# A change to a kernel

A Trainium2 kernel in raw Bass. Each change is traced through the code before it is run; then its result is given, and at the end why.

## The inputs

From the reference program:

~~~python
kernel_name = 'mk_sandwich_d2_jaxref_r4_8460d9'
~~~

The reference program's inputs, by name, type and shape:

~~~text
L0_attn_tokens: float32 [2, 1024, 512]
L0_attn_Wqg: float32 [512, 3072]
L0_attn_Wkv: float32 [512, 3072]
L0_attn_Wo: float32 [2048, 512]
L0_attn_ls_iaw: float32 [16]
L0_attn_ls_hws: float32 [16]
L0_ffn_gate_up_packed: int32 [2816, 64]
L0_ffn_gate_up_scales: float16 [4, 2816]
L0_ffn_down_packed: int32 [512, 176]
L0_ffn_down_scales: float16 [11, 512]
L1_attn_Wq: float32 [512, 512]
L1_attn_Wk: float32 [128, 512]
L1_attn_Wv: float32 [128, 512]
L1_attn_Wo: float32 [512, 512]
L1_ffn_gate_w: float32 [1408, 512]
L1_ffn_up_w: float32 [1408, 512]
L1_ffn_down_w: float32 [512, 1408]
L1_ffn_gate_s: float32 [1408]
L1_ffn_up_s: float32 [1408]
L1_ffn_down_s: float32 [512]
~~~

## The kernel

This version passes the check below. Parts that the changes do not touch are left out, as marked.

~~~python
import math
from collections import namedtuple
from contextlib import ExitStack
import concourse.bass as bass
from concourse import mybir
F32 = mybir.dt.float32
F32R = mybir.dt.float32r
BF16 = mybir.dt.bfloat16
F16 = mybir.dt.float16
I32 = mybir.dt.int32
ALU = mybir.AluOpType
ACT = mybir.ActivationFunctionType
AX = mybir.AxisListType
P = 128
B, N, D = 2, 1024, 512
NT = N // P
KD = D // P
H0, DK, DV = 16, 64, 128
HW = DK + DV
INTER = 1408
KI = INTER // P
G1, GS1, HD1 = 8, 4, 16
C1 = D + 2 * G1 * HD1
LN_EPS, RMS_EPS, NORM_EPS = 1e-5, 1e-6, 1e-12
# ... lines 25 to 30 stand in the diff
    def __enter__(self):
        return self
# ... lines 33 to 38 left out
    def part(self, name):
        p = Stage(self.nc, name)
        p.ctx, p.sems = self.ctx, self.sems
        return p
    def sb(self, name, shape, dt=F32):
        return self.ctx.enter_context(self.nc.sbuf_tensor(f"{self.name}_{name}", shape, dt))
    def ps(self, name, shape=(P, 512), dt=F32):
        return self.ctx.enter_context(self.nc.psum_tensor(f"{self.name}_{name}", list(shape), dt))
    def sem(self, name):
        s = self.ctx.enter_context(self.nc.semaphore(f"{self.name}_{name}"))
        self.sems.append(s)
        return s
class Region:
    def __init__(self, nc, base, tag, lo=0):
        self.nc, self.base, self.tag, self.at = nc, base, tag, lo
    def sb(self, name, shape, dt=F32):
        t = self.nc.alloc_sbuf_tensor_at(f"{self.tag}_{name}", shape, dt, offset=self.base + 4 * self.at)
        self.at += math.prod(shape[1:]) * {F32: 4, F32R: 4, I32: 4, F16: 2}[dt] // 4
        return t
# ... lines 58 to 60 left out
    def tensor(self, pe, t):
        pass
    def scalar(self, act, t):
        pass
    def vector(self, dve, t):
        pass
class Chain:
    def __init__(self, eng, sem):
        self.eng, self.sem, self.count, self.base = eng, sem, 0, 0
# ... lines 70 to 81 left out
    for _ in range(3):
        link(dve.scalar_tensor_tensor(out=tmp, in0=y, scalar=-0.5, in1=x, op0=ALU.mult, op1=ALU.mult))
        link(dve.tensor_tensor(tmp, tmp, y, ALU.mult))
        link(dve.scalar_tensor_tensor(out=y, in0=tmp, scalar=1.5, in1=y, op0=ALU.add, op1=ALU.mult))
# ... lines 86 to 93 left out
    for scale in COLUMN_SCALES:
        link(dve.scalar_tensor_tensor(out=tmp, in0=x, scalar=y, in1=y, op0=ALU.mult, op1=ALU.mult))
        link(dve.scalar_tensor_tensor(out=y, in0=tmp, scalar=-3 * scale * scale, in1=y, op0=ALU.add, op1=ALU.mult))
# ... lines 97 to 100 left out
    s_fill, s_ident, s_scal, s_e, s_fillm = (st.sem(n) for n in ("fill", "ident", "scal", "e", "fillm"))
# ... lines 102 to 104 left out
        def _(sp):
            for j, name in enumerate(("ls_iaw", "ls_hws")):
                sp.dma_start(raw[:, j, :], K[name].rearrange("(o h) -> o h", o=1).to_broadcast([P, H0])).then_inc(s_scal, 16)
# ... lines 108 to 120 left out
        def _(act):
            act.wait_ge(s_scal, 32)
            act.activation(K["scal"][:, 0:2, :], raw[:], ACT.Exp).then_inc(s_e, 1)
# ... lines 124 to 126 left out
            dve.tensor_copy(K["ident_r"][:], K["ident"][:])
            dve.tensor_copy(K["ident_b"][:], K["ident"][:])
# ... lines 129 to 135 left out
    SLOTS = 6
    def __init__(self, st, mem, tr_ps, K, x_in, prefetch=()):
        self.K, self.x_in, self.prefetch, self.tr_ps = K, x_in, prefetch, tr_ps
# ... lines 139 to 141 left out
        self.spare = st.sb("spare", [P, 1])
        self.s_load = [st.sem(f"load{t}") for t in range(NT)]
        self.s_stat, self.s_hat, self.s_tr, self.s_dve = st.sem("stat"), st.sem("hat"), st.sem("tr"), st.sem("dve")
        self.s_xt_hi, self.s_xt_lo, self.s_prefetch = st.sem("xt_hi"), st.sem("xt_lo"), st.sem("prefetch")
# ... lines 146 to 151 left out
        for dst, source in self.prefetch:
# ... lines 153 to 157 left out
        link = Chain(dve, self.s_dve)
        link.body(self.links)
        tiles = range(half * NT // 2, (half + 1) * NT // 2)
        cols = slice(half * NT // 2, (half + 1) * NT // 2)
# ... lines 162 to 191 left out
        xT, dst = self.K["xT"], slice(t * P, (t + 1) * P)
# ... lines 193 to 195 left out
def enter_first(nc, st, K, x_in, prefetch):
    e = EnterTokens(st, st, [st.ps(f"tr{i}") for i in range(2)], K, x_in, prefetch)
    with nc.Block() as block:
        @block.sync
        def _(sp):
            for t in range(4):
                e.load(sp, t)
            e.fetch(sp)
            for t in range(4, NT):
                e.load(sp, t)
            e.fetched(sp)
        @block.tensor
        def _(pe):
            for t in range(NT):
                e.transposes(pe, t)
        @block.scalar
        def _(act):
            e.hat(act, 0)
            e.hat(act, 1)
            for t in range(NT):
                e.xt_hi(act, t)
                if t + 2 < NT:
                    e.hat(act, t + 2)
        @block.vector
        def _(dve):
            e.moments(dve, 0)
            e.xt_lo(dve, 0)
            e.xt_lo(dve, 1)
# ... lines 224 to 230 stand in the diff
    ident, xT = K["ident"], K["xT"]
    if bufs:
        lhs, x_sb, new_sb, hat_sb, u_sb = bufs
# ... lines 234 to 241 left out
    order = [(t, c) for t in range(NT) for c in range(CH)]
    if between:
        order = [(t, c) for t in range(2) for c in range(CH - 1)] + [(t, CH - 1) for t in range(2)] + order[2 * CH:]
# ... lines 245 to 247 left out
    spare = st.sb("spare", [P, 1])
    stats, mv = st.sb("stats", [P, 2, 6]), st.sb("mv", [P, 2, 2])
    sm = [st.sb(f"sm{i}", [P, 4, 2]) for i in range(2)]
    s_load, s_store = [st.sem("load0"), st.sem("load1")], [st.sem("store0"), st.sem("store1")]
    s_u, s_new, s_stat, s_hat, s_tr = st.sem("u"), st.sem("new"), st.sem("stat"), st.sem("hat"), st.sem("tr")
    s_lhs_hi, s_lhs_lo, s_mm = st.sem("lhs_hi"), st.sem("lhs_lo"), st.sem("mm")
    s_xt_hi, s_xt_lo, s_dve = st.sem("xt_hi"), st.sem("xt_lo"), st.sem("dve")
# ... lines 255 to 363 left out
    def vector(dve):
        link = Chain(dve, s_dve)
# ... lines 366 to 393 left out
        for t in range(NT):
# ... lines 395 to 428 left out
            dve.scalar_tensor_tensor(out=u_sb[p][:], in0=y, scalar=rstd[:, 0:1], in1=x_sb[p][:], op0=ALU.mult, op1=ALU.add).then_inc(s_u, 1)
# ... lines 430 to 438 left out
            xt_lo(NT - 2)
        extra.vector(dve, NT)
# ... lines 441 to 447 stand in the diff
            (w_raw[:, :, DK + HW:2 * HW], wq[:, :, bass.ds(n * HW + DK, DV)]),
            (w_raw[:, :, DK:DK + HW], wk[:, :, bass.ds(n * HW, HW)]))
def layer0_heads(nc, st, mem, K, Wqg, Wkv, fill_ps, sim_ps, agg_ps, wo, out0):
    ident, ident_r, xT, scal, oT = K["ident"], K["ident_r"], K["xT"], K["scal"], K["oT"]
    HALF = NT // 2
# ... lines 453 to 478 left out
    s_fill, s_free = st.sem("fill"), st.sem("free")
# ... lines 480 to 483 left out
    s_hc, s_dve = st.sem("hc"), st.sem("dve")
# ... lines 485 to 636 left out
        def sums_out(n):
            act.wait_ge(s_core, NT * n + NT + 2)
            act.activation(agg[:], agg_ps[:], ACT.Copy).then_inc(s_agg, 1)
            act.wait_ge(s_agg, n + 2)
            act.activation(osc[:], agg[:], ACT.Square).then_inc(s_asq, 1)
# ... lines 642 to 718 left out
        link = Chain(dve, s_dve)
# ... lines 720 to 835 left out
    def __init__(self, st, w, src, kc, cols, bufs=4, mem=None):
        self.w, self.src, self.kc, self.BUFS = w, src, kc, bufs
        self.raw = [(mem or st).sb(f"wraw{i}", [P, cols]) for i in range(bufs)]
        self.s_raw = [st.sem(f"sw_raw{i}") for i in range(bufs)]
        self.s_hi, self.s_lo = st.sem("sw_hi"), st.sem("sw_lo")
# ... lines 841 to 870 left out
        self.val = {"gu": mem.sb("val_gu", [P, KD, 2, P])}
# ... lines 872 to 891 left out
        scale = self.sc_gu[:] if which == "gu" else self.sc_down[:]
# ... lines 893 to 899 left out
        self.down = down_t.rearrange("(k p) o -> k p o", p=P)
# ... lines 901 to 909 left out
        for dst, source in gate_up_tile(raw, self.gate, self.up, i):
# ... lines 911 to 913 left out
class GateUp:
    ITEMS = [(0, 0), (1, 0), (0, 1), (1, 1)] + [(i, c) for i in range(2, KI) for c in range(2)]
    def __init__(self, st, mem, K, W, gu_ps, hT, wd, x_ready=None, sil_mem=None, flip=0):
        self.W, self.xT, self.hT, self.wd, self.gu_ps, self.x_ready = W, K["xT"], hT, wd, gu_ps, x_ready
# ... lines 918 to 922 left out
            W.val["down"] = mem.sb("val_down", [P, D])
# ... lines 924 to 926 left out
        self.s_mm, self.s_sil, self.s_h, self.s_dve = (st.sem(x) for x in ("mm", "sil", "h", "dve"))
# ... lines 928 to 939 left out
    def sync(self, sp, begun=0):
# ... lines 941 to 963 left out
    def tensor(self, pe, begun=0):
        for n in range(begun, len(self.ITEMS)):
            self.item(pe, n)
# ... lines 967 to 1017 left out
        link = Chain(dve, self.s_dve)
        link.body(self.links)
        for before in ("gu", "down"):
# ... lines 1021 to 1071 left out
    def h_ready(self, eng, t, c):
        eng.wait_ge(self.s_h, self.ITEMS.index((KI - 1, 0 if t < NT // 2 else 1)) + 1)
# ... lines 1074 to 1082 stand in the diff
        self.x_ready(pe, t)
        for a, (lo, up) in enumerate(((0, D), (D, C1))):
            if t >= 2:
                pe.wait_ge((self.s_q, self.s_kv)[a], t - 1)
            for k in range(KD):
                if t == 0 and a == 0:
                    self.weights.ready(pe, k)
                for x, y in PAIRS:
                    mm = pe.matmul(self.ps[t % 2][a][:, 0:up - lo], self.xT[x][:, k, t * P:(t + 1) * P], self.w[y][:, k, lo:up],
                                   start=(k == 0 and (x, y) == PAIRS[0]), stop=(k == KD - 1 and (x, y) == PAIRS[-1]))
# ... lines 1093 to 1128 stand in the diff
        self.gu, self.first, self.second, self.free = gu, first, second, free
    def sync(self, sp, t):
        if t == self.first - 2:
# ... lines 1132 to 1137 left out
    def tensor(self, pe, t):
        if t == NT - 1:
            self.gu.item(pe, 0)
        if t == NT:
            self.gu.item(pe, 1, (0,))
        if t == NT + 1:
            self.gu.item(pe, 1, (1,))
    def scalar(self, act, t):
        if t == self.first:
            self.gu.hi_gu(act, 0)
        if t == self.second:
            self.gu.hi_gu(act, 1)
        if t == NT - 1:
            self.gu.silu(act, 0)
# ... lines 1152 to 1161 left out
    def __init__(self, st, hi, raw, lo, src):
        self.w, self.raw, self.src = (hi, lo), raw, src
        self.s_raw, self.s_hi, self.s_lo = [st.sem(f"wo_raw{i}") for i in range(H0)], st.sem("wo_hi"), st.sem("wo_lo")
# ... lines 1165 to 1174 left out
class EnterAhead(Extra):
    def __init__(self, e):
        self.e = e
# ... lines 1178 to 1186 left out
    def tensor(self, pe, t):
        for i in {2: (0, 1), 3: (2, 3), 6: (4, 5), 7: (6, 7)}.get(t, ()):
            self.e.transposes(pe, i)
    def scalar(self, act, t):
        for i in {2: (0, 1), 3: (2, 3), 6: (4, 5), 7: (6, 7)}.get(t, ()):
            self.e.xt_hi(act, i)
        for i in {1: (0, 1), 2: (2, 3), 5: (4, 5), 6: (6, 7)}.get(t, ()):
            self.e.hat(act, i)
    def vector(self, dve, t):
        for i in {2: (0, 1), 3: (2, 3), 6: (4, 5), 7: (6, 7)}.get(t, ()):
            self.e.xt_lo(dve, i)
        if t == 0:
# ... lines 1199 to 1230 stand in the diff
            used = min(512, (i + 1) * P - lo)
            P1.append((i, lo, max(used, 256), used))
    P2 = []
    for h in range(2):
        for k in range(4 * h + 4):
            first = max(0, k * P - h * 512)
            P2.append((h, k, min(first, 256), first))
    SLOTS, NP1 = len(P2), len(P1)
    ORDER = [(s, 0) for s in range(LAG)]
# ... lines 1240 to 1243 left out
    STEPS = len(ORDER)
    LAST = [ORDER.index((s, 1)) for s in range(SLOTS)]
    assert STEPS == PAIR * NP1
    def weigh_at(n):
        return [s for s in range(SLOTS) if LAST[s] + 3 == n]
    def fills(g):
        out = [(3, "m", g, 1, 0), (5, "m", g, 1, 1)] if g >= 0 else []
        if g >= 1:
# ... lines 1252 to 1261 stand in the diff
        AT[x[1] == "o"] += 1
# ... lines 1263 to 1479 stand in the diff
        self.w, self.weights, self.y_ps, self.tr_ps, self.u, self.gu = w, weights, y_ps, tr_ps, x_sb, gu
        self.new = [st.sb(f"new{i}", [P, D]) for i in range(2)]
        self.spare = st.sb("spare", [P, 1])
# ... lines 1483 to 1485 left out
        self.s_load, self.s_store = [st.sem(f"load{t}") for t in range(NT)], [st.sem(f"store{p}") for p in range(2)]
        self.s_ctr, self.s_chi, self.s_clo, self.s_mm = (st.sem(x) for x in ("ctr", "chi", "clo", "mm"))
        self.s_u, self.s_new, self.s_stat, self.s_hat = (st.sem(x) for x in ("u", "new", "stat", "hat"))
        self.s_tr, self.s_xt_hi, self.s_xt_lo, self.s_dve = (st.sem(x) for x in ("tr", "xt_hi", "xt_lo", "dve"))
# ... lines 1490 to 1585 left out
        link = Chain(dve, self.s_dve)
# ... lines 1587 to 1647 left out
def program(nc, T, out, stages=99):
    ctx = ExitStack()
    with ctx:
        def sb(name, shape, dt=F32):
            return ctx.enter_context(nc.sbuf_tensor(name, shape, dt))
        K = {"ident": sb("ident", [P, P]), "ident_r": sb("ident_r", [P, P], F32R), "ident_b": sb("ident_b", [P, P], BF16),
             "mask_q": sb("mask_q", [P, P], BF16), "mask_k": sb("mask_k", [P, P], BF16), "scal": sb("scal", [P, 3, H0]),
             "ls_iaw": T["ls_iaw"], "ls_hws": T["ls_hws"],
             "xT": [sb("xT_hi", [P, KD, N], F32R), sb("xT_lo", [P, KD, N], F32R)]}
        sb("tokens", [P, H0 * N])
        X = nc.sbuf_base - 4 * H0 * N
# ... lines 1659 to 1666 stand in the diff
        x0, x4 = (x.rearrange("b (t p) d -> b t p d", p=P) for x in (T["tokens"], out))
        def tile_of(x, b):
            return lambda t: x[b, t]
        for b in range(B):
            tag = "ab"[b]
            first_head = head_weights(K["w_raw"], T["Wqg"], T["Wkv"], 0)
            if b == 0:
                with Stage(nc, "ina") as st:
# ... lines 1675 to 1680 stand in the diff
                y_ps = [sim_ps[0][:, i * D:(i + 1) * D] for i in range(2)]
                tr_ps = [sim_ps[1][:, i * D:(i + 1) * D] for i in range(2)]
                gu_ps = [[x[:] for x in fill_ps], [agg_ps[:, i * NT // 2:(i + 1) * NT // 2, :].rearrange("p t d -> p (t d)") for i in range(2)]]
                st.sb("other", [P, OTHER])
                Y = nc.sbuf_base - 4 * OTHER
                def at(lo, part, base=Y):
                    return Region(nc, base, part + tag, lo)
# ... lines 1688 to 1702 left out
                W = Fp4Weights(gu_st, low, T["gu_words"], T["gu_scales"], T["down_words"], T["down_scales"], T["shift"])
                gu = GateUp(gu_st, low, K, W, gu_ps, hT, wd, lambda pe, c: pe.wait_ge(out0.s_xt_lo, (c + 1) * NT // 2), at(22528, "gu0"))
                out0 = finish_tokens(out_st, None, K, tile_of(x0, b), tile_of(mid[0], b), kc=H0, src=K["oT"], w=(wo_hi, wo_lo),
                                     y_ps=y_ps, tr_ps=tr_ps, bufs=(lhs, x_sb, new_sb, hat_sb, u_sb), chunks=((0, 8), (8, 15), (15, 16)),
                                     w_ready=wo.ready, src_ready=lambda act, t, c: heads.out_ready(act, c),
                                     between=lambda pe: heads.transposes_last(pe),
# ... lines 1709 to 1718 stand in the diff
                def first_lo(dve):
                    down.split_lo(dve, 0, 0)
                    down.split_lo(dve, 0, 1)
                with nc.Block() as block:
                    @block.sync
                    def _(sp):
                        heads.sync(sp)
                        out0.sync(sp)
                        gu.sync(sp, begun=2)
                        out0.stored(sp)
                        down.sync(sp)
                        down.stored(sp)
                    @block.tensor
                    def _(pe):
                        heads.tensor(pe)
# ... lines 1734 to 1754 stand in the diff
                y_ps, tr_ps = [out_st.ps(f"y{i}") for i in range(2)], [out_st.ps(f"tr{i}") for i in range(2)]
                wd = [down_st.sb(f"wd{i}", [P, KI, D], F32R) for i in range(2)]
# ... lines 1757 to 1764 left out
                W = PlainWeights(gu_st, T["gate1"], T["up1"], T["down1"], T["gate_s"], T["up_s"])
                hT = Region(nc, X, "gu1" + tag).sb("hT", [P, KI, N])
                gu = GateUp(gu_st, gu_st, K, W, gu_ps, hT, wd, lambda pe, c: pe.wait_ge(out1.s_xt_lo, (c + 1) * NT // 2), flip=1)
                out1 = OutTokens(out_st, K, tile_of(mid[1], b), tile_of(mid[2], b), K["ctx"], chi, clo, w, weights,
                                 [*y_ps, *gu_ps[1], *gu_ps[0]], tr_ps, x_sb, gu)
                ds, s_ds = down_st.sb("down_s", [P, D]), down_st.sem("ds")
# ... lines 1771 to 1795 left out
                    def _(pe):
                        out1.tensor(pe)
                        gu.tensor(pe, begun=2)
                        down.tensor(pe)
                    @block.scalar
                    def _(act):
                        out1.scalar(act)
                        gu.scalar(act, begun=1, last=first_hi)
                        down.scalar(act)
                    @block.vector
                    def _(dve):
                        out1.vector(dve)
                        gu.vector(dve, begun=1, last=first_lo)
                        down.vector(dve)
# ... lines 1810 to 1831 left out
    T = {k: nc.dram_tensor(f"in_{k}", arrays[k].shape, mybir.dt.from_np(arrays[k].dtype), kind="ExternalInput").ap() for k in _IN}
# ... lines 1833 to 1836 left out
~~~

## The check

Each version is built for the chip and then run in the instruction-level simulator with its race detector on. The run must end, and the outputs must be finite and agree with the reference within bounds. A version can fail by a data race, a semaphore race, a deadlock, NaN or inf, wrong values, a read of memory that it has not written, or a refusal by the build. The simulator fills memory that was never written with NaN and refuses most reads of bytes that still belong to an earlier tile.

## Change 1, to the kernel above

~~~diff
--- before.py
+++ after.py
@@ -25,6 +25,8 @@
 RSQRT_MAGIC = float(0x5F3759DF)
 OTHER = 27 * N
 PAIRS = ((0, 0), (0, 1), (1, 0))
+def place(t):
+    return (t + NT // 2) % NT
 class Stage:
     def __init__(self, nc, name):
         self.nc, self.name, self.ctx, self.sems = nc, name, ExitStack(), []
@@ -224,7 +226,7 @@
             e.moments(dve, 1)
             for t in range(2, NT):
                 e.xt_lo(dve, t)
-Finish = namedtuple("Finish", "sync stored tensor split_hi scalar split_lo vector s_xt_lo s_lhs_lo order")
+Finish = namedtuple("Finish", "sync stored tensor split_hi scalar split_lo vector s_xt_lo s_lhs_lo order s_store")
 Heads = namedtuple("Heads", "sync tensor scalar vector out_ready transposes_last")
 def finish_tokens(st, mem, K, x_in, x_out, *, kc, src, w, y_ps, tr_ps=None, norm="layer", y_scale=None, more=True, bufs=None, chunks=None,
                   weights=None, w_ready=None, src_ready=None, transpose=None, x_mem=None, hat_mem=None, extra=Extra(), between=None):
@@ -441,7 +443,7 @@
         if more:
             xt_lo(NT - 1)
         extra.vector(dve, NT + 1)
-    return Finish(sync, stored, tensor, split_hi, scalar, split_lo, vector, s_xt_lo, s_lhs_lo, order)
+    return Finish(sync, stored, tensor, split_hi, scalar, split_lo, vector, s_xt_lo, s_lhs_lo, order, s_store)
 def head_weights(w_raw, Wqg, Wkv, n):
     wq, wk = (x.rearrange("(k p) c -> p k c", p=P) for x in (Wqg, Wkv))
     return ((w_raw[:, :, 0:DK], wq[:, :, bass.ds(n * HW, DK)]),
@@ -1074,9 +1076,10 @@
     def down_ready(self, pe, k):
         pe.wait_ge(self.s_lod, k + 1)
 class QkvProjection(Extra):
-    def __init__(self, st, w_mem, raw_mem, K, src, ps, qkv, x_ready):
+    def __init__(self, st, w_mem, raw_free, K, src, ps, qkv, x_ready):
         w = [w_mem.sb(f"wqkv{i}", [P, KD, C1], F32R) for i in range(2)]
-        self.weights = SplitWeights(st, w, src.rearrange("(k p) c -> p k c", p=P), KD, C1, bufs=2, mem=raw_mem)
+        self.weights = SplitWeights(st, w, src.rearrange("(k p) c -> p k c", p=P), KD, C1, bufs=2, mem=w_mem)
+        self.raw_free = raw_free
         self.w, self.xT, self.ps, self.qkv, self.x_ready = w, K["xT"], ps, qkv, x_ready
         self.s_mm, self.s_q, self.s_kv = st.sem("mm"), st.sem("q"), st.sem("kv")
     def project(self, pe, t):
@@ -1093,36 +1096,29 @@
             mm.then_inc(self.s_mm, 1)
     def read_q(self, act, t):
         act.wait_ge(self.s_mm, 2 * t + 1)
-        act.activation(self.qkv[:, t, 0:D], self.ps[t % 2][0][:], ACT.Copy).then_inc(self.s_q, 1)
+        act.activation(self.qkv[:, place(t), 0:D], self.ps[t % 2][0][:], ACT.Copy).then_inc(self.s_q, 1)
     def read_kv(self, dve, t):
         dve.wait_ge(self.s_mm, 2 * t + 2)
-        dve.tensor_copy(self.qkv[:, t, D:C1], self.ps[t % 2][1][:, 0:C1 - D]).then_inc(self.s_kv, 1)
+        dve.tensor_copy(self.qkv[:, place(t), D:C1], self.ps[t % 2][1][:, 0:C1 - D]).then_inc(self.s_kv, 1)
     def sync(self, sp, t):
+        if t == 0:
+            self.raw_free(sp)
         if 0 <= t < KD:
             self.weights.load_one(sp, t)
+    AT = {5: (0, 1), 6: (2,), 7: (3,), NT: (4,)}
     def tensor(self, pe, t):
-        if t == NT - 1:
-            self.project(pe, 0)
-        if t == NT:
-            self.project(pe, 1)
-        if t == NT + 1:
-            for i in range(2, NT):
-                self.project(pe, i)
+        for i in self.AT.get(t, ()):
+            self.project(pe, i)
     def scalar(self, act, t):
         if 1 <= t <= KD:
             self.weights.split_hi_one(act, t - 1)
-        if t == NT:
-            self.read_q(act, 0)
-        if t == NT + 1:
-            for i in range(1, NT):
-                self.read_q(act, i)
+        for i in self.AT.get(t, ()):
+            self.read_q(act, i)
     def vector(self, dve, t):
         if 1 <= t <= KD:
             self.weights.split_lo_one(dve, t - 1)
-        if t == NT:
-            self.read_kv(dve, 0)
-        if t == NT + 1:
-            for i in range(1, NT):
+        for i in self.AT.get(t, ()):
+            if i < 4:
                 self.read_kv(dve, i)
 class GateUpAhead(Extra):
     def __init__(self, gu, first, second, free=None):
@@ -1199,32 +1195,28 @@
             self.e.moments(dve, 0)
         if t == 5:
             self.e.moments(dve, 1)
-def layer1_heads(nc, st, K):
+def layer1_heads(nc, st, mem, late, K, qkv_proj, down, fill_ps, p1_ps, p2_ps, sum_ps):
     ident, ident_r, ident_b, mask_q, mask_k = (K[x] for x in ("ident", "ident_r", "ident_b", "mask_q", "mask_k"))
     qkv, ctx = K["qkv"], K["ctx"]
     HALF, BANKS, RING, LAG, TRIPLE = NT // 2, 3, 6, 4, 3
     ROWS, MROW, PAIR = 64, 3 * HD1, 2
-    qa = [st.sb(f"qa{e}", [P, NT, PAIR, P], F32R) for e in range(2)]
-    ka = [st.sb(f"ka{e}", [P, NT, P], F32R) for e in range(2)]
-    va = [st.sb(f"va{e}", [P, NT, 32]) for e in range(2)]
-    late = K["late"]
+    ex = [[mem.sb(f"ex{c}{j}", [P, 512]) for j in range(GS1)] for c in range(RING)]
+    qa = [mem.sb(f"qa{e}", [P, NT, PAIR, P], F32R) for e in range(2)]
+    ka = [mem.sb(f"ka{e}", [P, NT, P], F32R) for e in range(2)]
+    va = [mem.sb(f"va{e}", [P, NT, 32]) for e in range(2)]
     qt = [[late.sb(f"qt{e}{p}", [P, N], F32R) for p in range(PAIR)] for e in range(TRIPLE)]
     kt = [late.sb(f"kt{e}", [P, N], F32R) for e in range(TRIPLE)]
-    ex = [[st.sb(f"ex{c}{j}", [P, 512]) for j in range(GS1)] for c in range(RING)]
-    mx = [st.sb(f"mx{p}", [P, 2, NT, 2]) for p in range(PAIR)]
-    mm_ = st.sb("m", [P, 2, NT])
-    sums = st.sb("sums", [P, N])
-    causal = st.sb("causal", [P, 512])
-    rden = st.sb("rden", [P, HALF, GS1])
-    fill_ps = st.ps("fill")
-    p1_ps = [st.ps(f"p1{i}") for i in range(BANKS)]
-    p2_ps = [st.ps(f"p2{i}") for i in range(BANKS)]
-    sum_ps = st.ps("sum")
+    mx = [mem.sb(f"mx{p}", [P, 2, NT, 2]) for p in range(PAIR)]
+    mm_ = mem.sb("m", [P, 2, NT])
+    sums = mem.sb("sums", [P, N])
+    causal = mem.sb("causal", [P, 512])
+    rden = mem.sb("rden", [P, HALF, GS1])
+    assert mem.at <= OTHER - NT * C1 and late.at <= 2 * HALF * 2 * N
     s_ka, s_qa, s_va = st.sem("ka"), st.sem("qa"), st.sem("va")
     s_fill, s_free, s_freeo = st.sem("fill"), st.sem("free"), st.sem("freeo")
     s_p1, s_max, s_mq = st.sem("p1"), st.sem("max"), st.sem("mq")
     s_p2, s_exp, s_av, s_sum = st.sem("p2"), st.sem("exp"), st.sem("av"), st.sem("sum")
-    s_dve, s_pool, s_init = st.sem("dve"), st.sem("pool"), st.sem("init")
+    s_dve, s_pool = st.sem("dve"), st.sem("pool")
     P1 = []
     for i in range(NT):
         for lo in range(0, (i + 1) * P, 512):
@@ -1252,10 +1244,13 @@
             out += [(6, "o", g - 1, 0, 0), (7, "o", g - 1, 0, 1)]
         if g + 1 < G1:
             out += [(9, "q", g + 1, 1, 0), (10, "q", g + 1, 1, 1), (20, "m", g + 1, 0, 0), (22, "m", g + 1, 0, 1)]
+        if g < 0:
+            out += [(4, "k", 0, 0, 1), (4, "q", 0, 0, 1)]
         if g + 2 < G1:
             out += [(14, "k", g + 2, 0, 0), (15, "k", g + 2, 0, 1), (17, "q", g + 2, 0, 0), (18, "q", g + 2, 0, 1)]
         return sorted(out)
-    FIRST = [(0, "k", 0, 0, 0), (0, "k", 0, 0, 1), (0, "q", 0, 0, 0), (0, "q", 0, 0, 1)]
+    FIRST = [(0, "k", 0, 0, 0), (0, "q", 0, 0, 0)]
+    EARLY = 4
     TAIL = [(0, "o", G1 - 1, 0, 0), (0, "o", G1 - 1, 0, 1)]
     FILLED, FREED, AT = {}, {}, [0, 0]
     for x in FIRST + [y for g in range(-1, G1) for y in fills(g)] + TAIL:
@@ -1263,217 +1258,241 @@
         FILLED[x[1:]] = sum(AT)
         FREED[x[1:]] = (s_freeo if x[1] == "o" else s_free, AT[x[1] == "o"])
     FILL_ORDER = sorted(FILLED, key=FILLED.get)
-    with nc.Block() as block:
-        @block.tensor
-        def _(pe):
-            pe.sem_inc(s_av, RING)
-            def fill(x):
-                _, kind, g, p, h = x
+    def tensor(pe):
+        pe.sem_inc(s_av, RING)
+        def fill(x):
+            _, kind, g, p, h = x
+            if kind == "k":
+                pe.wait_ge(s_ka, g + 2 if g else h + 1)
+            if kind == "q":
+                pe.wait_ge(s_qa, g + 2 if g else h + 1)
+            if kind == "m":
+                pe.wait_ge(s_mq, PAIR * g + p + 1)
+            if kind == "o":
+                pe.wait_ge(s_sum, 2 * g + h + 2)
+            n = FILLED[x[1:]]
+            if n > 1:
+                pe.wait_ge(*FREED[FILL_ORDER[n - 2]])
+            for t in range(HALF):
+                tile, cols = h * HALF + t, slice(t * P, (t + 1) * P)
                 if kind == "k":
-                    pe.wait_ge(s_ka, g + 1)
-                if kind == "q":
-                    pe.wait_ge(s_qa, g + 1)
-                if kind == "m":
-                    pe.wait_ge(s_mq, PAIR * g + p + 1)
-                if kind == "o":
-                    pe.wait_ge(s_sum, 2 * g + h + 2)
-                n = FILLED[x[1:]]
-                if n > 1:
-                    pe.wait_ge(*FREED[FILL_ORDER[n - 2]])
-                for t in range(HALF):
-                    tile, cols = h * HALF + t, slice(t * P, (t + 1) * P)
-                    if kind == "k":
-                        tr = pe.transpose(fill_ps[:, cols].bitcast(F32R), ka[g % 2][:, tile, :], ident_r[:])
-                    elif kind == "o":
-                        tr = pe.transpose(fill_ps[:, cols], sums[:, tile * P:(tile + 1) * P], ident[:])
-                    else:
-                        tr = pe.transpose(fill_ps[:, cols].bitcast(F32R), qa[g % 2][:, tile, p, :], ident_r[:])
-                tr.then_inc(s_fill, 1)
-            def pass1(g, p, c):
-                i, lo, n, used = P1[c]
-                if c == 0:
-                    pe.wait_ge(*FREED["q", g, p, 1])
-                for h in range(2):
-                    at = 2 * (NP1 * (PAIR * g + p) + c) + h
-                    rows = slice(ROWS * h, ROWS * h + MROW)
-                    pe.wait_ge(s_max, at + 1)
-                    mm = pe.matmul(p1_ps[at % BANKS][:, 0:n], qt[g % TRIPLE][p][rows, i * P:(i + 1) * P],
-                                   kt[g % TRIPLE][rows, lo:lo + n], start=True, stop=True)
-                    mm.then_inc(s_p1, 1)
-            def pass2(g, n):
-                s, p = ORDER[n]
-                h2, k, lo, first = P2[s]
-                diag = k * P - h2 * 512
-                if s == 0:
-                    pe.wait_ge(*FREED["m", g, p, 0])
-                if s == HALF:
-                    pe.wait_ge(*FREED["m", g, p, 1])
-                if diag >= 0:
-                    for h in range(2):
-                        at = 2 * (STEPS * g + n) + h
-                        pe.wait_ge(s_exp, at + 1)
-                        pe.matmul(p2_ps[at % BANKS][:, diag:diag + P], ident_b[:], mask_k[:], start=True, stop=False, skip_group_check=True)
+                    tr = pe.transpose(fill_ps[:, cols].bitcast(F32R), ka[g % 2][:, place(tile), :], ident_r[:])
+                elif kind == "o":
+                    tr = pe.transpose(fill_ps[:, cols], sums[:, tile * P:(tile + 1) * P], ident[:])
+                else:
+                    tr = pe.transpose(fill_ps[:, cols].bitcast(F32R), qa[g % 2][:, place(tile), p, :], ident_r[:])
+            tr.then_inc(s_fill, 1)
+        def pass1(g, p, c):
+            i, lo, n, used = P1[c]
+            if c == 0:
+                pe.wait_ge(*FREED["q", g, p, 0 if g == 0 and p == 0 else 1])
+            if c == EARLY and g == 0 and p == 0:
+                pe.wait_ge(*FREED["q", 0, 0, 1])
+            for h in range(2):
+                at = 2 * (NP1 * (PAIR * g + p) + c) + h
+                rows = slice(ROWS * h, ROWS * h + MROW)
+                pe.wait_ge(s_max, at + 1)
+                mm = pe.matmul(p1_ps[at % BANKS][:, 0:n], qt[g % TRIPLE][p][rows, i * P:(i + 1) * P],
+                               kt[g % TRIPLE][rows, lo:lo + n], start=True, stop=True)
+                mm.then_inc(s_p1, 1)
+        def pass2(g, n):
+            s, p = ORDER[n]
+            h2, k, lo, first = P2[s]
+            diag = k * P - h2 * 512
+            if s == 0:
+                pe.wait_ge(*FREED["m", g, p, 0])
+            if s == HALF:
+                pe.wait_ge(*FREED["m", g, p, 1])
+            if diag >= 0:
                 for h in range(2):
                     at = 2 * (STEPS * g + n) + h
-                    rows = slice(ROWS * h, ROWS * h + ROWS)
                     pe.wait_ge(s_exp, at + 1)
-                    pe.matmul(p2_ps[at % BANKS][:, lo:512], kt[g % TRIPLE][rows, k * P:(k + 1) * P],
-                              qt[g % TRIPLE][p][rows, h2 * 512 + lo:(h2 + 1) * 512], start=(diag < 0), stop=True,
-                              skip_group_check=True).then_inc(s_p2, 1)
-            def weigh(g, s):
-                h, k, lo, first = P2[s]
-                if k == 0:
-                    pe.wait_ge(s_sum, 2 * g + h + 1)
-                if s == 0:
-                    pe.wait_ge(s_va, g + 1)
-                pe.wait_ge(s_exp, 2 * (STEPS * g + LAST[s]) + 2 + BANKS)
-                for j in range(GS1):
-                    mm = pe.matmul(sum_ps[32 * j:32 * j + 32, first:512], va[g % 2][:, k, :],
-                                   ex[s % RING][j][:, first:512], start=(k == 0), stop=(k == 4 * h + 3))
-                mm.then_inc(s_av, 1)
-            def turn(g):
-                todo = fills(g)
-                for n in range(STEPS):
-                    for x in todo:
-                        if x[0] == n:
-                            fill(x)
-                    if g >= 0:
-                        pass2(g, n)
-                    if g + 1 < G1:
-                        pass1(g + 1, n // NP1, n % NP1)
-                    if g >= 0:
-                        for s in weigh_at(n):
-                            weigh(g, s)
-                    if g >= 1:
-                        for s in weigh_at(n + STEPS):
-                            weigh(g - 1, s)
-            for x in FIRST:
-                fill(x)
-            for g in range(-1, G1):
-                turn(g)
-            for n in range(3):
-                for s in weigh_at(n + STEPS):
-                    weigh(G1 - 1, s)
-            for x in TAIL:
-                fill(x)
-        @block.scalar
-        def _(act):
-            act.sem_inc(s_exp, BANKS)
-            act.sem_inc(s_sum, 1)
-            def read_fill(x):
-                _, kind, g, p, h = x
-                act.wait_ge(s_fill, FILLED[x[1:]])
-                cols = slice(h * 512, (h + 1) * 512)
-                dst = kt[g % TRIPLE] if kind == "k" else qt[g % TRIPLE][p]
-                act.activation(dst[:, cols], fill_ps[:], ACT.Copy).then_inc(s_free, 1)
-            def exps(g, n):
-                s, p = ORDER[n]
-                h2, k, lo, first = P2[s]
-                for h in range(2):
-                    at = 2 * (STEPS * g + n) + h
-                    act.wait_ge(s_p2, at + 1)
-                    act.wait_ge(s_av, SLOTS * g + s + 1)
-                    act.activation(ex[s % RING][2 * p + h][:, first:512], p2_ps[at % BANKS][:, first:512], ACT.Exp,
-                                   scale=HD1 ** -0.5).then_inc(s_exp, 1)
-            def sums_out(g, h):
-                act.wait_ge(s_av, SLOTS * g + (HALF if h == 0 else SLOTS) + RING)
+                    pe.matmul(p2_ps[at % BANKS][:, diag:diag + P], ident_b[:], mask_k[:], start=True, stop=False, skip_group_check=True)
+            for h in range(2):
+                at = 2 * (STEPS * g + n) + h
+                rows = slice(ROWS * h, ROWS * h + ROWS)
+                pe.wait_ge(s_exp, at + 1)
+                pe.matmul(p2_ps[at % BANKS][:, lo:512], kt[g % TRIPLE][rows, k * P:(k + 1) * P],
+                          qt[g % TRIPLE][p][rows, h2 * 512 + lo:(h2 + 1) * 512], start=(diag < 0), stop=True,
+                          skip_group_check=True).then_inc(s_p2, 1)
+        def weigh(g, s):
+            h, k, lo, first = P2[s]
+            if k == 0:
+                pe.wait_ge(s_sum, 2 * g + h + 1)
+            if s == 0:
+                pe.wait_ge(s_va, g + 2)
+            pe.wait_ge(s_exp, 2 * (STEPS * g + LAST[s]) + 2 + BANKS)
+            for j in range(GS1):
+                mm = pe.matmul(sum_ps[32 * j:32 * j + 32, first:512], va[g % 2][:, place(k), :],
+                               ex[s % RING][j][:, first:512], start=(k == 0), stop=(k == 4 * h + 3))
+            mm.then_inc(s_av, 1)
+        def turn(g):
+            todo = fills(g)
+            for n in range(STEPS):
+                for x in todo:
+                    if x[0] == n:
+                        fill(x)
+                if g >= 0:
+                    pass2(g, n)
+                if g + 1 < G1 and (g >= 0 or n >= EARLY):
+                    pass1(g + 1, n // NP1, n % NP1)
+                if g >= 0:
+                    for s in weigh_at(n):
+                        weigh(g, s)
                 if g >= 1:
-                    act.wait_ge(s_fill, FILLED["o", g - 1, 0, h])
-                act.activation(sums[:, h * 512:(h + 1) * 512], sum_ps[:], ACT.Copy).then_inc(s_sum, 1)
-            def turn(g):
-                todo = fills(g)
-                for n in range(STEPS):
-                    for x in todo:
-                        if x[0] == n and x[1] != "o":
-                            read_fill(x)
-                    if g >= 1 and n == 3:
-                        sums_out(g - 1, 1)
-                    if g >= 0 and n == LAST[HALF - 1] + 4:
-                        sums_out(g, 0)
-                    if g >= 0:
-                        exps(g, n)
-            for x in FIRST:
-                read_fill(x)
-            for g in range(-1, G1):
-                turn(g)
-            sums_out(G1 - 1, 1)
-        @block.gpsimd
-        def _(pool):
-            link = Chain(pool, s_pool)
-            def build(g):
-                if g >= 2:
-                    pool.wait_ge(s_fill, FILLED["m", g - 2, 1, 1])
-                ks = qkv[:, :, D + g * HD1:D + (g + 1) * HD1].unsqueeze(2).to_broadcast([P, NT, 2, HD1])
-                vs = qkv[:, :, D + G1 * HD1 + g * HD1:D + G1 * HD1 + (g + 1) * HD1]
-                qs = qkv[:, :, g * GS1 * HD1:(g + 1) * GS1 * HD1].rearrange("p t (j d) -> p t j d", j=GS1)
-                k2 = ka[g % 2][:].rearrange("p t (h r) -> p t h r", h=2)
-                q4 = qa[g % 2][:].rearrange("p t a (h r) -> p t (a h) r", h=2)
-                part = [slice(i * HD1, (i + 1) * HD1) for i in range(3)]
-                link(pool.tensor_copy(k2[:, :, :, part[0]], ks))
-                pool.tensor_copy(k2[:, :, :, part[2]], ks)
-                pool.tensor_tensor(k2[:, :, :, part[1]], ks, k2[:, :, :, part[0]].bitcast(F32), ALU.subtract).then_inc(s_ka, 1)
-                link(pool.tensor_copy(q4[:, :, :, part[0]], qs))
-                pool.tensor_copy(q4[:, :, :, part[1]], qs)
-                pool.tensor_tensor(q4[:, :, :, part[2]], qs, q4[:, :, :, part[0]].bitcast(F32), ALU.subtract).then_inc(s_qa, 1)
-                if g >= 2:
-                    pool.wait_ge(s_av, SLOTS * (g - 1) + RING)
-                pool.tensor_copy(va[g % 2][:, :, 0:HD1], vs).then_inc(s_va, 1)
-            pool.wait_ge(s_init, 6)
-            for g in range(G1):
-                build(g)
-        @block.vector
-        def _(dve):
-            link = Chain(dve, s_dve)
-            dve.sem_inc(s_max, BANKS)
+                    for s in weigh_at(n + STEPS):
+                        weigh(g - 1, s)
+        qkv_proj.project(pe, 5)
+        for x in FIRST:
+            fill(x)
+        pass1(0, 0, 0)
+        pass1(0, 0, 1)
+        qkv_proj.project(pe, 6)
+        pass1(0, 0, 2)
+        pass1(0, 0, 3)
+        qkv_proj.project(pe, 7)
+        for g in range(-1, G1):
+            turn(g)
+        for n in range(3):
+            for s in weigh_at(n + STEPS):
+                weigh(G1 - 1, s)
+        for x in TAIL:
+            fill(x)
+    def scalar(act):
+        act.sem_inc(s_exp, BANKS)
+        act.sem_inc(s_sum, 1)
+        def read_fill(x):
+            _, kind, g, p, h = x
+            act.wait_ge(s_fill, FILLED[x[1:]])
+            cols = slice(h * 512, (h + 1) * 512)
+            dst = kt[g % TRIPLE] if kind == "k" else qt[g % TRIPLE][p]
+            act.activation(dst[:, cols], fill_ps[:], ACT.Copy).then_inc(s_free, 1)
+        def exps(g, n):
+            s, p = ORDER[n]
+            h2, k, lo, first = P2[s]
+            for h in range(2):
+                at = 2 * (STEPS * g + n) + h
+                act.wait_ge(s_p2, at + 1)
+                act.wait_ge(s_av, SLOTS * g + s + 1)
+                act.activation(ex[s % RING][2 * p + h][:, first:512], p2_ps[at % BANKS][:, first:512], ACT.Exp,
+                               scale=HD1 ** -0.5).then_inc(s_exp, 1)
+        def sums_out(g, h):
+            act.wait_ge(s_av, SLOTS * g + (HALF if h == 0 else SLOTS) + RING)
+            if g >= 1:
+                act.wait_ge(s_fill, FILLED["o", g - 1, 0, h])
+            act.activation(sums[:, h * 512:(h + 1) * 512], sum_ps[:], ACT.Copy).then_inc(s_sum, 1)
+        def turn(g):
+            todo = fills(g)
+            for n in range(STEPS):
+                for x in todo:
+                    if x[0] == n and x[1] != "o":
+                        read_fill(x)
+                if g >= 1 and n == 3:
+                    sums_out(g - 1, 1)
+                if g >= 0 and n == LAST[HALF - 1] + 4:
+                    sums_out(g, 0)
+                if g >= 0:
+                    exps(g, n)
+        qkv_proj.read_q(act, 5)
+        for p in range(2):
+            act.wait_ge(down.s_store[p], 16 * (NT // 2))
+        for x in FIRST:
+            read_fill(x)
+        qkv_proj.read_q(act, 6)
+        qkv_proj.read_q(act, 7)
+        for g in range(-1, G1):
+            turn(g)
+        sums_out(G1 - 1, 1)
+    def gpsimd(pool):
+        link = Chain(pool, s_pool)
+        def pads():
+            pool.wait_ge(down.s_lhs_lo, 2 * NT)
             for e in range(2):
                 spare = ka[e][:].rearrange("p t (h r) -> p t h r", h=2)
-                link(dve.memset(spare[:, :, :, MROW:ROWS].bitcast(F32), 0.0))
-                dve.memset(spare[:, :, :, MROW:MROW + 2].bitcast(F32), -1.0).then_inc(s_init, 1)
-                dve.memset(qa[e][:].rearrange("p t a (h r) -> p (t a h) r", h=2)[:, :, MROW:ROWS].bitcast(F32), 0.0).then_inc(s_init, 1)
-                link(dve.memset(va[e][:], 0.0))
-                dve.memset(va[e][:, :, HD1:HD1 + 1], 1.0).then_inc(s_init, 1)
-            for p in range(PAIR):
-                link(dve.memset(mx[p][:], -3.0e38))
-            dve.memset(causal[:, 0:512 - P], 0.0)
-            link(dve.tensor_copy(causal[:, 512 - P:512], mask_q[:]))
-            def maxima(g, p, c):
-                i, lo, n, used = P1[c]
-                for h in range(2):
-                    at = 2 * (NP1 * (PAIR * g + p) + c) + h
-                    dve.wait_ge(s_p1, at + 1)
-                    scores, best = p1_ps[at % BANKS][:, 0:used], mx[p][:, h, i, lo // 512:lo // 512 + 1]
-                    if i * P < lo + used:
-                        dve.tensor_tensor_reduce(out=scores, in0=scores, in1=causal[:, 512 - used:512], scale=1.0, scalar=-3.0e38,
-                                                 op0=ALU.add, op1=ALU.max, accum_out=best).then_inc(s_max, 1)
-                    else:
-                        dve.tensor_reduce(best, scores, AX.X, ALU.max).then_inc(s_max, 1)
-                if c == NP1 - 1:
-                    q2 = qa[g % 2][:, :, p, :].rearrange("p t (h r) -> p h t r", h=2)
-                    dve.wait_ge(s_max, 2 * NP1 * (PAIR * g + p + 1) + BANKS)
-                    link(dve.tensor_tensor(mm_[:], mx[p][:, :, :, 0], mx[p][:, :, :, 1], ALU.max))
-                    link(dve.tensor_copy(q2[:, :, :, MROW], mm_[:]))
-                    dve.tensor_tensor(q2[:, :, :, MROW + 1], mm_[:], q2[:, :, :, MROW].bitcast(F32), ALU.subtract).then_inc(s_mq, 1)
-                    dve.wait_ge(s_mq, PAIR * g + p + 1)
-            def output(x):
-                _, _, g, _, h = x
-                dve.wait_ge(s_fill, FILLED[x[1:]])
-                y = fill_ps[:].rearrange("p (t j c) -> p t j c", t=HALF, j=GS1)
-                link(dve.reciprocal(rden[:], y[:, :, :, HD1]))
-                dst = ctx[:, h * HALF:(h + 1) * HALF, g * GS1 * HD1:(g + 1) * GS1 * HD1].rearrange("p t (j d) -> p t j d", j=GS1)
-                dve.tensor_tensor(dst, y[:, :, :, 0:HD1], rden[:].unsqueeze(3).to_broadcast([P, HALF, GS1, HD1]), ALU.mult).then_inc(s_freeo, 1)
-                dve.wait_ge(s_freeo, 2 * g + h + 1)
-            def turn(g):
-                todo = fills(g)
-                for n in range(STEPS):
-                    for x in todo:
-                        if x[0] == n and x[1] == "o":
-                            output(x)
-                    if g + 1 < G1:
-                        maxima(g + 1, n // NP1, n % NP1)
-            for g in range(-1, G1):
-                turn(g)
-            for x in TAIL:
-                output(x)
+                link(pool.memset(spare[:, :, :, MROW:ROWS].bitcast(F32), 0.0))
+                link(pool.memset(spare[:, :, :, MROW:MROW + 2].bitcast(F32), -1.0))
+                link(pool.memset(qa[e][:].rearrange("p t a (h r) -> p (t a h) r", h=2)[:, :, MROW:ROWS].bitcast(F32), 0.0))
+                link(pool.memset(va[e][:], 0.0))
+                link(pool.memset(va[e][:, :, HD1:HD1 + 1], 1.0))
+        def build(g, tiles):
+            ks = qkv[:, tiles, D + g * HD1:D + (g + 1) * HD1].unsqueeze(2).to_broadcast([P, tiles.stop - tiles.start, 2, HD1])
+            vs = qkv[:, tiles, D + G1 * HD1 + g * HD1:D + G1 * HD1 + (g + 1) * HD1]
+            qs = qkv[:, tiles, g * GS1 * HD1:(g + 1) * GS1 * HD1].rearrange("p t (j d) -> p t j d", j=GS1)
+            k2 = ka[g % 2][:, tiles, :].rearrange("p t (h r) -> p t h r", h=2)
+            q4 = qa[g % 2][:, tiles].rearrange("p t a (h r) -> p t (a h) r", h=2)
+            part = [slice(i * HD1, (i + 1) * HD1) for i in range(3)]
+            link(pool.tensor_copy(k2[:, :, :, part[0]], ks))
+            pool.tensor_copy(k2[:, :, :, part[2]], ks)
+            pool.tensor_tensor(k2[:, :, :, part[1]], ks, k2[:, :, :, part[0]].bitcast(F32), ALU.subtract).then_inc(s_ka, 1)
+            link(pool.tensor_copy(q4[:, :, :, part[0]], qs))
+            pool.tensor_copy(q4[:, :, :, part[1]], qs)
+            pool.tensor_tensor(q4[:, :, :, part[2]], qs, q4[:, :, :, part[0]].bitcast(F32), ALU.subtract).then_inc(s_qa, 1)
+            if g >= 2:
+                pool.wait_ge(s_av, SLOTS * (g - 1) + RING)
+            pool.tensor_copy(va[g % 2][:, tiles, 0:HD1], vs).then_inc(s_va, 1)
+        pads()
+        for h in range(2):
+            pool.wait_ge(qkv_proj.s_q, HALF * (h + 1))
+            pool.wait_ge(qkv_proj.s_kv, HALF * (h + 1))
+            build(0, slice(HALF * (1 - h), HALF * (2 - h)))
+        for g in range(1, G1):
+            if g >= 2:
+                pool.wait_ge(s_fill, FILLED["m", g - 2, 1, 1])
+            build(g, slice(0, NT))
+    def vector(dve):
+        link = Chain(dve, s_dve)
+        dve.sem_inc(s_max, BANKS)
+        qkv_proj.read_kv(dve, 4)
+        for p in range(PAIR):
+            link(dve.memset(mx[p][:], -3.0e38))
+        dve.memset(causal[:, 0:512 - P], 0.0)
+        link(dve.tensor_copy(causal[:, 512 - P:512], mask_q[:]))
+        def maxima(g, p, c):
+            i, lo, n, used = P1[c]
+            for h in range(2):
+                at = 2 * (NP1 * (PAIR * g + p) + c) + h
+                dve.wait_ge(s_p1, at + 1)
+                scores, best = p1_ps[at % BANKS][:, 0:used], mx[p][:, h, place(i), lo // 512:lo // 512 + 1]
+                if i * P < lo + used:
+                    dve.tensor_tensor_reduce(out=scores, in0=scores, in1=causal[:, 512 - used:512], scale=1.0, scalar=-3.0e38,
+                                             op0=ALU.add, op1=ALU.max, accum_out=best).then_inc(s_max, 1)
+                else:
+                    dve.tensor_reduce(best, scores, AX.X, ALU.max).then_inc(s_max, 1)
+            if c == NP1 - 1:
+                q2 = qa[g % 2][:, :, p, :].rearrange("p t (h r) -> p h t r", h=2)
+                dve.wait_ge(s_max, 2 * NP1 * (PAIR * g + p + 1) + BANKS)
+                link(dve.tensor_tensor(mm_[:], mx[p][:, :, :, 0], mx[p][:, :, :, 1], ALU.max))
+                link(dve.tensor_copy(q2[:, :, :, MROW], mm_[:]))
+                dve.tensor_tensor(q2[:, :, :, MROW + 1], mm_[:], q2[:, :, :, MROW].bitcast(F32), ALU.subtract).then_inc(s_mq, 1)
+                dve.wait_ge(s_mq, PAIR * g + p + 1)
+        def output(x):
+            _, _, g, _, h = x
+            dve.wait_ge(s_fill, FILLED[x[1:]])
+            y = fill_ps[:].rearrange("p (t j c) -> p t j c", t=HALF, j=GS1)
+            link(dve.reciprocal(rden[:], y[:, :, :, HD1]))
+            dst = ctx[:, h * HALF:(h + 1) * HALF, g * GS1 * HD1:(g + 1) * GS1 * HD1].rearrange("p t (j d) -> p t j d", j=GS1)
+            dve.tensor_tensor(dst, y[:, :, :, 0:HD1], rden[:].unsqueeze(3).to_broadcast([P, HALF, GS1, HD1]), ALU.mult).then_inc(s_freeo, 1)
+            dve.wait_ge(s_freeo, 2 * g + h + 1)
+        def turn(g):
+            todo = fills(g)
+            for n in range(STEPS):
+                for x in todo:
+                    if x[0] == n and x[1] == "o":
+                        output(x)
+                if g + 1 < G1 and (g >= 0 or n >= EARLY):
+                    maxima(g + 1, n // NP1, n % NP1)
+        qkv_proj.read_kv(dve, 5)
+        maxima(0, 0, 0)
+        maxima(0, 0, 1)
+        qkv_proj.read_kv(dve, 6)
+        maxima(0, 0, 2)
+        maxima(0, 0, 3)
+        qkv_proj.read_kv(dve, 7)
+        for g in range(-1, G1):
+            turn(g)
+        for x in TAIL:
+            output(x)
+    return tensor, scalar, gpsimd, vector
 class OutTokens:
     def __init__(self, st, K, x_in, x_out, ctx, chi, clo, w, weights, y_ps, tr_ps, x_sb, gu):
         self.K, self.x_in, self.x_out, self.ctx, self.chi, self.clo = K, x_in, x_out, ctx, chi, clo
@@ -1659,8 +1678,8 @@
         K["oT"] = Region(nc, X, "held").sb("oT", [P, NT, H0, P])
         SPARE, LAST = KI * N, 14 * N
         K["w_raw"] = Region(nc, X, "held", LAST).sb("w_raw", [P, KD, 2 * HW])
-        late = Region(nc, X, "held")
-        K["ctx"], K["cT"] = late.sb("ctx", [P, NT, D]), late.sb("cT", [P, KD, N])
+        K["ctx"] = Region(nc, X, "held").sb("ctx", [P, NT, D])
+        LATE = 6 * N
         with Stage(nc, "const") as st:
             constants(nc, st, K)
         mid = [nc.dram_tensor(f"mid{i}", (B, N, D), F32, kind="Internal").ap().rearrange("b (t p) d -> b t p d", p=P) for i in range(3)]
@@ -1675,6 +1694,7 @@
                     enter_first(nc, st, K, tile_of(x0, 0), first_head)
             with Stage(nc, "layer0" + tag) as st:
                 heads_st, out_st, gu_st, down_st, qkv_st = (st.part(x + tag) for x in ("heads0", "out0", "gu0", "down0", "qkv1"))
+                late_st = st.part("heads1" + tag)
                 fill_ps = [heads_st.ps(f"fill{i}") for i in range(2)]
                 sim_ps = [heads_st.ps(f"sim{i}", (P, N)) for i in range(2)]
                 agg_ps = heads_st.ps("agg_ps", (P, NT, DV))
@@ -1709,10 +1729,12 @@
                                      extra=GateUpAhead(gu, 5, 6, lambda sp: sp.wait_ge(out0.s_lhs_lo, out0.order.index((4, 2)) + 1)))
                 heads = layer0_heads(nc, heads_st, at(0, "heads0"), K, T["Wqg"], T["Wkv"], fill_ps, sim_ps, agg_ps, wo, out0)
                 K["qkv"] = at(OTHER - NT * C1, "qkv1").sb("qkv", [P, NT, C1])
-                qkv = QkvProjection(qkv_st, at(0, "qkv1", X), at(23552, "qkv1"), K, T["Wqkv1"], gu_ps, K["qkv"],
+                qkv = QkvProjection(qkv_st, at(0, "qkv1", X), lambda sp: sp.wait_ge(gu.s_mm, 4 * KI), K, T["Wqkv1"], gu_ps, K["qkv"],
                                     lambda pe, t: pe.wait_ge(down.s_xt_lo, t + 1))
                 down = finish_tokens(down_st, at(low.at, "down0", X), K, tile_of(mid[0], b), tile_of(mid[1], b), kc=KI, src=hT, w=wd, norm="rms",
                                      y_ps=y_ps, tr_ps=tr_ps, w_ready=gu.down_ready, src_ready=gu.h_ready, extra=qkv)
+                late = Region(nc, X, "heads1" + tag, LATE)
+                heads1 = layer1_heads(nc, late_st, at(0, "heads1"), late, K, qkv, down, y_ps[0], [y_ps[1], *tr_ps], [*gu_ps[1], gu_ps[0][0]], gu_ps[0][1])
                 def first_hi(act):
                     down.split_hi(act, 0, 0)
                     down.split_hi(act, 0, 1)
@@ -1734,21 +1756,24 @@
                         out0.tensor(pe)
                         gu.tensor(pe, begun=2)
                         down.tensor(pe)
+                        heads1[0](pe)
                     @block.scalar
                     def _(act):
                         heads.scalar(act)
                         out0.scalar(act)
                         gu.scalar(act, begun=1, last=first_hi)
                         down.scalar(act)
+                        heads1[1](act)
                     @block.vector
                     def _(dve):
                         heads.vector(dve)
                         out0.vector(dve)
                         gu.vector(dve, begun=1, last=first_lo)
                         down.vector(dve)
-            with Stage(nc, "heads1" + tag) as st:
-                K["late"] = Region(nc, X, "heads1" + tag, late.at - KD * N)
-                layer1_heads(nc, st, K)
+                        heads1[3](dve)
+                    @block.gpsimd
+                    def _(pool):
+                        heads1[2](pool)
             with Stage(nc, "ffn1" + tag) as st:
                 out_st, gu_st, down_st = st.part("out1" + tag), st.part("gu1" + tag), st.part("down1" + tag)
                 gu_ps = [[gu_st.ps(f"gu{c}{a}") for a in range(2)] for c in range(2)]
~~~

### Trace

1. Hunks in order.
 - `place(t)` adds a rotation by 4 of the token tiles.
 - `Finish` now exposes `s_store`.
 - `QkvProjection`: raw buffers move to `w_mem`, `raw_free` is added, qkv slots become `place(t)`, and projections spread over t=5..8 with 5..7 deferred.
 - `layer1_heads` becomes four functions using regions `mem` and `late` and borrowed PSUM. Group 0 is built in halves, `s_init` goes, and pads move to Pool.
 - `program`: `K["cT"]` goes, `LATE = 6 * N`, and heads1 joins the layer-0 block on four engines.

2. Does `mem` fit under qkv? In words: ex 12288, qa 4096, ka 2048, va 512, mx 64, m 16, sums 1024, causal 512, rden 16, total 20576. The limit is 27648 - 6144 = 21504. `late` starts at 6144, with qt 6144 and kt 3072, ending at 15360 against 16384. Both asserts hold.

3. Raw weights: each wqkv is 4*768 = 3072 words, so the pair fills X 0..6144 and raw X 6144..7680. This lies in the layer-0 low area. SP waits `gu.s_mm` at `4 * KI` = 44. There are 22 items, each with two parts according to `item(pe, 1, (0,))`. The increment lines and the placement of the FP4 down scratch are left out, so neither is decided here.

4. Does qt[0][0] (X 6144..7168) overwrite raw too early? Its ACT write follows `s_fill`, and PE fills follow `project`, which waits for split weights. All raw readers precede it.

5. What of down's buffers under `late`? ACT waits `down.s_store[p]` at 16*4 = 64 per slot, so all eight stores have landed. The last lhs and hat readers are PE instructions before the fill; the Trainium skill says matmuls complete in program order.

6. Pads: Pool writes qa, ka and va at Y 12288..18944 after `down.s_lhs_lo` reaches 16. That protects hT readers, but would not protect wd, which PE still reads. The placement lines of hT and wd are left out. Putting ex first, and early tokens in slots 4..7, fits hT at 11264..22528 and wd below; ex is written only after pass2. No printed line contradicts that.

7. The qkv slots: tokens 0..3 use slots 4..7, starting at 24576; tokens 4..7 use slots 0..3, starting at 21504. Slots 0 and 1 reach below 22528, inside the supposed hT. Token 4 is read out at t=8, after all the down lhs work, so the rotation serves this overlap.

8. Projection handshake:
 - `project(2)` at t=6 needs s_q and s_kv at 1, met by reads at t=5.
 - `project(5)` needs 4 and 4, met at t=7.
 - `project(6)` needs 5 and 5: `read_q(4)` at t=8 and `read_kv(4)` at the head of `vector`.
 - `project(7)` needs 6 and 6, met by `read_q(5)` and `read_kv(5)`, both ahead of it. DVE runs `read_kv(5)` before `maxima(0,0,0)`, so no circle forms.

9. First half of group 0: Pool waits for 4 and 4, then builds `slice(4, 8)`, tokens 0..3, raising s_ka and s_qa to 1. `FIRST` needs 1. pass1 c=0..3 has lo=0 and i<=3, reading only columns 0..511. The second half needs 8 and 8, produced by `read_q(7)` and `read_kv(7)`, neither waiting for that half. At n=4 the k and q second halves wait for 2, then c=4 waits for `FREED["q", 0, 0, 1]`.

10. Counts afterwards: group 1 raises s_ka, s_qa and s_va to 3, matching `g + 2`. `weigh(0, 0)` waits for 2, which covers both halves. NP1 is 4 + 8 = 12 and STEPS 24. Turn -1 skips n=0..3 on both PE and DVE, while c=0..3 run explicitly before it. No score is missed or doubled. ACT and PE follow the same sorted fills.

11. Permutation: fills read `place(tile)`, so qt and kt are in token order. mx is indexed `place(i)`, matching the slot order of q2. V uses `place(k)`. sums and ctx stay in token order. For early tokens mx column 1 remains -3.0e38. Values agree.

12. Pads against builds: each Pool memset is linked before the next, and build follows. The -1 rows and ones column are written last. DVE writes MROW only after scores whose fill required `s_qa`. Removing `s_init` leaves no wait orphaned, and none of these operands is PSUM, which Pool may not touch.

13. Gate PSUM: projections leave `gu_ps` readers at `read_q(7)` and `read_kv(7)`. pass2 begins after `FREED["m", 0, 0, 0]`, behind ACT's `read_q(7)` and behind `s_mq`, later on DVE than `read_kv(7)`. sum_ps is first written later still. Fill bank `y_ps[0]` follows the final transposes, whose hat input depends on the down results; those middle lines are left out.

14. Does pass1 overwrite tr_ps before `xt_lo` has read it? Banks are [y_ps[1], tr_ps[0], tr_ps[1]]. at=1 and at=2 are released by `dve.sem_inc(s_max, BANKS)`, placed after down's vector code. `project(5)` only certifies xt_lo count 6; counts 7 and 8 are required later. The Trainium skill warns that a sequencer-only increment need not follow completion of earlier engine work. Whether `sem_inc` drains, or the hidden tail of down waits for its last `xt_lo`, is not shown. In time, ACT also holds the first fill for the final tile's store, then two fill copies run before pass1. That makes overlap unlikely but is not a formal DVE edge. This remains a possible data race, not an established one.

15. Semaphore names use part `heads1` plus the batch tag and tensor names differ, so no reuse appears. The ctx write over wqkv follows an "o" fill, behind every projection on PE.

16. Slots, counts and permutation close. The riskiest new access is pass1's at=2 write into tr_ps[1]; its printed release is `dve.sem_inc(s_max, BANKS)` behind the DVE transposed reads. If that increment does not order completion, a data race comes first; the `gu.s_mm` count ranks after it. The printed lines favour a pass, with doubt remaining at that bank.

Verdict before the run: it passes the check (chance of passing: 66 in 100).

### Result

The version failed with a data race.

~~~text
PsumBankConflict: PSUM bank conflict (core 0): PE WRITE(heads0a_sim1) and the earlier DVE READ(heads0a_sim1) both use PSUM bank 4, partitions 0-31, and nothing orders them: the earlier instruction is DVE instruction #1615 and engine PE is only synchronized with DVE instructions through #1614.
Prior Instruction I-11820 : DVE TensorTensor wait:S[down0a_xt_hi]>=7 out=[dt.float32r@xT_lo_set+768:[[4096, 128], [1024, 4], [1, 128]]] in=[dt.float32@heads0a_sim1_set:[[1024, 128], [1, 512]], dt.float32@xT_hi_set+768:[[4096, 128], [1024, 4], [1, 128]]] op=AluOpType.subtract  update:S[down0a_xt_lo]++1
Current Instruction I-3966 :  PE Matmult wait:S[heads1a_max]>=2 out=[dt.float32@heads0a_sim1_set:[[1024, 128], [1, 256]]] in=[dt.float32r@heads1a_kt0_465_set+65536:[[1024, 48], [1, 256]], dt.float32r@heads1a_qt00_459_set+65536:[[1024, 48], [1, 128]]] start_tensor_calc=True stop_tensor_calc=True tile_size=(64, 128) tile_position=(64, 0)  update:S[heads1a_p1]++1
~~~

## Trying a fix

Step 14 found this: `I-3966` is the `at=1` write to `tr_ps[0]` after `heads1a_max >= 2`; `I-11820`, DVE #1615, is token 6's read, raising `down0a_xt_lo` to 7. PE is ordered only through #1614. Waiting for `NT` also covers token 7's read of `tr_ps[1]`.

~~~diff
--- before.py
+++ after.py
@@ -1346,4 +1346,5 @@
         for x in FIRST:
             fill(x)
+        pe.wait_ge(down.s_xt_lo, NT)
         pass1(0, 0, 0)
         pass1(0, 0, 1)
~~~

Count 8 is posted by the last transposed read, so both `tr_ps` banks are free before pass1. DVE raises it in `down.vector`, ahead of all its heads1 work, and `project(7)` already needs it, so no circle forms. The `gu_ps` banks are ordered by `s_mq` and later `s_free` counts. The main risk is a second fault hidden behind this one, in the `mem` or `late` overlaps whose placement is left out. Chance of passing: 82 in 100.

The patched version passed the check.

In the run the conflict is gone and the check reports no second fault; the patched version was not run on a chip. The body of `xt_lo` is left out: that count 8 comes with the read of `tr_ps[1]` is inferred from the message for token 6 and from the two banks taking turns. The patch cures the fault. It also holds the at=0 write to `y_ps[1]`, which needs no `s_xt_lo` count, and the at=1 write, which needs only 7, so their overlap with down's last `xt_lo` is given up. A wait for 7 before `pass1(0, 0, 0)` and one for 8 before `pass1(0, 0, 1)` would order the same two reads and hold the at=1 write less; this was not run.

## Why change 1 failed

The Trainium skill's PSUM page gives the deciding rule: semaphore operations are sequencer instructions, which wait for earlier engine work to be dispatched, not completed. The credit from `dve.sem_inc(s_max, BANKS)` therefore proves nothing about down's last two `xt_lo` reads. Before the change, pass1 ran in a separate Stage and Block, so that credit had no reader of down to release.

A chip does not hold the write back: the same page says that PE and DVE in one bank and quadrant at once raise `PSUM_COLLISION` and that colliding reads return wrong data. Whether the two overlap in time is not run.

The trace in hindsight. Step 14 found the unordered place and then let it go: "This remains a possible data race, not an established one." It left open whether `sem_inc` drains, although the PSUM page classes semaphore operations as sequencer-only, with no completion guarantee. It also offered elapsed time, "makes overlap unlikely", where the check asks for an ordering edge.

The hidden-tail doubt was weak: the printed end of `vector` is `xt_lo(NT - 1)` and then `extra.vector(dve, NT + 1)`, and the `sem_inc` opens the heads1 DVE code. With `project(5)` reaching count 6 and `project(6)` coming after `pass1(0, 0, 1)`, the gap was in print but for the parts of `finish_tokens` that are left out, the body of `xt_lo` among them.

Step 16 named at=2 on `tr_ps[1]` as riskiest. The first conflict is one write earlier, on `tr_ps[0]`. The at=2 write against `xt_lo(7)` likely had the same fault, and the wait in the patched version covers it.

To carry over. When a stage is merged into an earlier block and borrows its PSUM banks, check that each first write is ordered, directly or through a chain of waits, after the completion of the old bank's last reader. An initial credit given by a bare `sem_inc` on the reader's engine, with no wait for the reads and no drain before it, does not prove that the reads have completed.
